# Two layers of cross-attention with shared, routed and gated expert feed-forwards

A Trainium2 kernel in Tile, and a series of changes to it. Each change is traced through the code, then its result is given.

The kernel keeps 2048 tokens of width 256 in `xs`, as 16 tiles of 128 rows, and runs a first attention over 1601 context rows in blocks of four tiles. TensorE forms scores and projections in PSUM banks, ScalarE and VectorE evacuate and normalise them, and GpSimd adds up the rows of exponentials. Each token then goes to two of eight routed experts: `slot` gives its row in the DRAM tensor `rows_in`, where every expert starts at a multiple of 128 rows, and 39 slot tiles pass through `arrive`, `up`, `turn` and `down` into `rows_out`. A second layer gathers those results, attends both ways with the context, interpolates `rows_sub` to the token grid and applies two gated experts before the output is stored. The accesses of each SBUF, PSUM and DRAM tile are tracked, and the waits between engines and DMAs follow from them.

## The inputs

The reference program's inputs, by name, type and shape:

~~~text
x: float32 [1, 2048, 256]
ctx_1024: float32 [1, 1601, 256]
L0_xattn_Wq: float32 [256, 128]
L0_xattn_Wk: float32 [256, 128]
L0_xattn_Wv: float32 [256, 128]
L0_xattn_Wo: float32 [128, 256]
L0_xattn_bo: float32 [256]
L0_xattn_Wfc: float32 [256, 256]
L0_xattn_ln_gamma: float32 [256]
L0_xattn_ln_beta: float32 [256]
L0_ffn_router_w: float32 [8, 256]
L0_ffn_expert_bias: float32 [8]
L0_ffn_w1: float32 [8, 512, 256]
L0_ffn_w3: float32 [8, 512, 256]
L0_ffn_w2: float32 [8, 256, 512]
L0_ffn_sw1: float32 [2, 512, 256]
L0_ffn_sw3: float32 [2, 512, 256]
L0_ffn_sw2: float32 [2, 256, 512]
L1_xattn_Wq_c: float32 [256, 256]
L1_xattn_bq_c: float32 [256]
L1_xattn_Wk_s: float32 [256, 256]
L1_xattn_bk_s: float32 [256]
L1_xattn_Wv_s: float32 [256, 256]
L1_xattn_bv_s: float32 [256]
L1_xattn_Wq_s: float32 [256, 256]
L1_xattn_bq_s: float32 [256]
L1_xattn_Wk_c: float32 [256, 256]
L1_xattn_bk_c: float32 [256]
L1_xattn_Wv_c: float32 [256, 256]
L1_xattn_bv_c: float32 [256]
L1_xattn_Wg: float32 [256, 512]
L1_xattn_bg: float32 [256]
L1_ffn_gate_W: float32 [8, 256]
L1_ffn_expert_W: float32 [8, 256, 256]
L1_ffn_out_W: float32 [256, 256]
~~~

## The kernel

This version passes the check below. Parts that the changes do not touch are left out, as marked.

~~~python
import math
from contextlib import ExitStack
import concourse.bass as bass
import concourse.tile as tile
from concourse import mybir
from concourse.masks import make_identity, make_upper_triangular
from concourse._compat import with_exitstack
F32 = mybir.dt.float32
I32 = mybir.dt.int32
U32 = mybir.dt.uint32
AF = mybir.ActivationFunctionType
ALU = mybir.AluOpType
AX = mybir.AxisListType
PSUM = bass.MemoryType.PSUM
P = 128
S = 2048
SC = 1601
D = 256
DC = D // P
NT = S // P
NCT = (SC + P - 1) // P
SCP = NCT * P
BT = 4
NB = NT // BT
BW = BT * P
HID0 = 128
HID = 512
NHC = HID // P
NSH = 2
NE = 8
NX = NSH + NE
NSLOT = 2 * NT + NE - 1
EPS = 1e-5
TOP_P = 0.3
@with_exitstack
def xattn_ffn_kernel(ctx: ExitStack, tc: tile.TileContext, t: dict, out: bass.AP):
    nc = tc.nc
    def sbuf(stack, name, bufs=1, side="left"):
        return stack.enter_context(tc.tile_pool(name=name, bufs=bufs, side=side, reuse_waits="tile"))
    const = sbuf(ctx, "const")
    ps_s = ctx.enter_context(tc.tile_pool(name="ps_s", bufs=4, space=PSUM))
    ps_m = ctx.enter_context(tc.tile_pool(name="ps_m", bufs=2, space=PSUM))
    ps_t = ctx.enter_context(tc.tile_pool(name="ps_t", bufs=2, space=PSUM))
    def bank(pool):
        return pool.tile([P, 512], F32, name={id(ps_s): "sc", id(ps_m): "mm", id(ps_t): "tp"}[id(pool)])
    def load(pool, name, shape, eng=None):
        w = pool.tile(shape, F32, name=name)
        (eng or nc.sync).dma_start(w, t[name])
        return w
    def load_row(pool, name, n, eng=None):
        w = pool.tile([P, n], F32, name=name)
        (eng or nc.sync).dma_start(w, t[name].partition_broadcast(P))
        return w
    def load_ctxT(pool):
        w = pool.tile([P, DC, SC], F32, name="ctxT")
        for lo in range(0, SC, 512):
            hi = min(lo + 512, SC)
            nc.sync.dma_start(w[:, :, lo:hi], t["ctxT"][:, :, lo:hi])
        return w
    rows_in = tc.dram_tile([NSLOT * P, D], F32, name="rows_in")
    rows_out = tc.dram_tile([NSLOT * P, D], F32, name="rows_out")
    rows_sub = tc.dram_tile([SC, 2 * D], F32, name="rows_sub")
    xs = const.tile([P, NT, D], F32, name="xs")
    tw = const.tile([P, NT, 2], F32, name="tw")
    slot = const.tile([P, 2, NT], U32, name="slot")
    owner = const.tile([P, NSLOT], I32, name="owner")
    zero = const.tile([P, D], F32, name="zero")
    ident = const.tile([P, P], F32, name="ident")
    ones = const.tile([P, P], F32, name="ones")
    fold = {n: const.tile([P, DC, D], F32, name="fold_" + n) for n in ("s", "c")}
    fbias = {n: const.tile([P, DC], F32, name="fbias_" + n) for n in ("s", "c")}
    wvs = const.tile([P, DC, D + 1], F32, name="wv_s")
    ffw = ExitStack()
    ffw_pool = sbuf(ffw, "ffw", 2, "right")
    a0 = ExitStack()
    raw = sbuf(a0, "raw", 1, "right")
    wx0 = sbuf(a0, "wx0")
    x_tiled = t["x"].rearrange("o (n p) d -> p (o n) d", p=P)
    def load_x(b, eng):
        eng.dma_start(xs[:, b * BT : (b + 1) * BT, :], x_tiled[:, b * BT : (b + 1) * BT, :])
    wk0 = load(wx0, "wk0", [P, DC, HID0])
    load_x(0, nc.scalar)
# ... lines 83 to 86 left out
    wv0 = load(wx0, "wv0", [P, DC, HID0])
    load_x(1, nc.sync)
    beta = load_row(wx0, "beta", D)
    wo0 = load(wx0, "wo0", [P, D])
    load_x(2, nc.sync)
    load_x(3, nc.sync)
    gamma = load_row(wx0, "gamma", D)
    rw = load(const, "rw", [P, DC, NE])
    rbias = load_row(const, "rbias", NE)
    def expert(e):
        a = ffw_pool.tile([P, DC, HID], F32, name="ew1")
        nc.sync.dma_start(a, t["ew1"][e])
        g = ffw_pool.tile([P, DC, HID], F32, name="ew3")
        nc.sync.dma_start(g, t["ew3"][e])
        o = ffw_pool.tile([P, NHC, D], F32, name="ew2")
        nc.sync.dma_start(o, t["ew2"][e])
        return a, g, o
# ... lines 104 to 109 left out
    def copy(i, dst, src):
        if i % 2:
            nc.scalar.copy(dst, src)
        else:
            nc.vector.tensor_copy(dst, src)
    def rstd_of(pool, mv, n):
        ve = pool.tile([P, BT], F32, name="ve")[:, :n]
        nc.vector.tensor_scalar(ve, mv[:, :n, 1], EPS, None, ALU.add)
        seed = pool.tile([P, BT], I32, name="seed")[:, :n]
# ... lines 119 to 122 left out
        for k in range(3):
            u = pool.tile([P, BT], F32, name="newton")[:, :n]
            nc.vector.tensor_tensor(u, y, y, ALU.mult)
            nc.vector.tensor_tensor(u, u, ve, ALU.mult)
            new = pool.tile([P, BT], F32, name=f"rstd{k}")[:, :n]
# ... lines 128 to 130 left out
    def shift_of(pool, mv, rs, n):
        nm = pool.tile([P, BT], F32, name="nmean")
        nc.vector.scalar_tensor_tensor(nm[:, :n], mv[:, :n, 0], -1.0, rs, ALU.mult, ALU.mult)
        return nm
    def layernorm(first, n, pool, h, on_act=False):
        st = pool.tile([P, BT, 6], F32, name="st")
        mv = pool.tile([P, BT, 2], F32, name="mv")
        for j in range(n):
            nc.vector.bn_stats(st[:, j, :], xs[:, first + j, :])
            nc.vector.bn_aggr(mv[:, j, :], st[:, j, :])
        rs = rstd_of(pool, mv, n)
        if on_act:
            nm = shift_of(pool, mv, rs, n)
        for j in range(n):
            if on_act:
                nc.scalar.activation(
                    h[:, j, :], xs[:, first + j, :], AF.Identity, bias=nm[:, j : j + 1], scale=rs[:, j : j + 1]
                )
            else:
                nc.vector.tensor_scalar(
                    h[:, j, :], xs[:, first + j, :], mv[:, j, 0:1], rs[:, j : j + 1], ALU.subtract, ALU.mult
                )
        return h
    def turn_block(pool, h, evac):
        for c in range(h.shape[2] // P):
            tp = bank(pool)
            for j in range(BT):
                nc.tensor.transpose(tp[:, j * P : (j + 1) * P], h[:, j, c * P : (c + 1) * P], ident)
            evac(c, tp)
    def turn_pair(pool, h):
        tp = bank(pool)
        for c in range(DC):
            for j in range(2):
                nc.tensor.transpose(
                    tp[:, (c * 2 + j) * P : (c * 2 + j + 1) * P], h[:, j, c * P : (c + 1) * P], ident
                )
        return tp
    def project_T(pool, w, src, first, n, evac):
        for lo in range(first, n, 512):
            hi = min(lo + 512, n)
            for o in range(w.shape[2] // P):
                ps = bank(pool)
                for c in range(DC):
                    nc.tensor.matmul(
                        ps[:, : hi - lo], w[:, c, o * P : (o + 1) * P], src[:, c, lo:hi],
                        start=(c == 0), stop=(c == DC - 1),
                    )
                evac(o, slice(lo, hi), ps[:, : hi - lo])
    def project(pool, w, src, first, end, evac):
        n = w.shape[2]
        for i in range(first, end):
            r = min(P, src.shape[2] - i * P)
            ps = bank(pool)
            for c in range(DC):
                nc.tensor.matmul(
                    ps[:r, :n], src[:, c, i * P : i * P + r], w[:, c, :],
                    start=(c == 0), stop=(c == DC - 1),
                )
            evac(i, r, ps[:r, :n])
    def parts_of(n):
        return [min(P, n - lo) for lo in range(0, n, P)]
    def score_tiles(pools):
        ep, sp = pools
        return ep.tile([P, ep_tiles, 512], F32, name="e"), sp.tile([P, 512], F32, name="m")
    def scores(em, kT, nk, q, w, beta, step=None, first=0, end=None):
        nd = kT.shape[1]
        e, m = em
# ... lines 198 to 213 left out
    def shift_exp(pools, e, m, nk, w, each=None):
# ... lines 215 to 220 left out
        nmx = sp.tile([P, BT, 1], F32, name="nmx")
# ... lines 222 to 241 left out
    def weigh(e, v, nk, j, c, between=None):
        rows = parts_of(nk)
        ov = bank(ps_m)
        for k, r in enumerate(rows):
            if between is not None and k in (3, 8):
                next(between)
            nc.tensor.matmul(
                ov[:c, : D + 1], e[:r, k, j * P : j * P + c], v[:r, k, :], start=(k == 0), stop=(k == len(rows) - 1)
            )
        return ov
    with ExitStack() as ph:
# ... lines 253 to 259 left out
        kT = keep.tile([P, 1, SC], F32, name="kT")
        v = keep.tile([P, NCT, HID0], F32, name="v")
        woT = keep.tile([P, DC, HID0], F32, name="woT")
        wofc = keep.tile([P, D], F32, name="wofc")
        project_T(ps_s, wk0, ctxT, 0, SC, lambda o, cols, ps: nc.scalar.copy(kT[:, o, cols], ps))
        qscale = 1.0 / math.sqrt(HID0)
        def rows_before(b):
            h = layernorm(b * BT, BT, work, once.tile([P, BT, D], F32, name="h"), on_act=True)
            mine = xs[:, b * BT : (b + 1) * BT, :]
            nc.gpsimd.tensor_tensor(mine, mine, beta.unsqueeze(1).to_broadcast([P, BT, D]), ALU.add)
            return h
        def before(b, h):
            hT = work.tile([P, DC, BW], F32, name="hT")
            hbT = work.tile([P, DC, BW], F32, name="hbT")
            def evac(c, tp):
                nc.scalar.copy(hT[:, c, :], tp)
                nc.scalar.activation(hbT[:, c, :], tp, AF.Identity, bias=bo0[:, c : c + 1])
            turn_block(ps_s, h, evac)
            qT = work.tile([P, 1, BW], F32, name="qT")
            project_T(ps_s, wq0, hT, 0, BW, lambda o, cols, ps: nc.scalar.mul(qT[:, o, cols], ps, qscale))
            past = work.tile([P, BT, D], F32, name="past", bufs=3)
# ... lines 281 to 290 left out
        def after(b, oT, rden, past):
            st = sp.tile([P, BT, 6], F32, name="st2")
            mv = sp.tile([P, BT, 2], F32, name="mv2")
# ... lines 294 to 308 left out
            for j in range(BT):
                y, xt = past[:, j, :], xs[:, b * BT + j, :]
                nc.vector.scalar_tensor_tensor(y, y, mv[:, j, 0:1], gamma, ALU.subtract, ALU.mult)
                nc.vector.scalar_tensor_tensor(xt, y, rs[:, j : j + 1], xt, ALU.mult, ALU.add)
        ready = {0: before(0, rows_before(0))}
        tp = bank(ps_m)
# ... lines 315 to 322 left out
        for b in range(NB + 1):
# ... lines 324 to 326 left out
            if b < NB:
                qT, past = ready.pop(b)
                e, m = em = score_tiles(pools)
                scores(em, kT, SC, qT, BW, None)
                acc = sp.tile([P, BW], F32, name="acc")
                def each(r, k0, k1, b=b, e=e, acc=acc):
                    for k in range(k0, k1):
                        if k == 1:
                            add = nc.gpsimd.tensor_tensor(acc, e[:, 0, :], e[:, 1, :], ALU.add)
                            if b == 0:
                                with tc.issue_after(add.ins):
                                    nc.gpsimd.memset(zero, 0.0)
                                nc.sync.dma_start(
                                    rows_in.rearrange("(n p) d -> p n d", p=P),
                                    zero.unsqueeze(1).to_broadcast([P, NSLOT, D]),
                                )
                        elif k:
                            nc.gpsimd.tensor_tensor(acc[:r, :], acc[:r, :], e[:r, k, :], ALU.add)
                between = shift_exp(pools, e, m, SC, BW, each)
                new = (b, e, acc, past)
            if last is None:
# ... lines 348 to 352 left out
            else:
                n, e, acc, past = last
                ov = bank(ps_m)
                for k, r in enumerate(parts_of(SC)):
                    if between is not None and k in (3, 7):
                        next(between)
                    nc.tensor.matmul(ov, v[:r, k, :], e[:r, k, :], start=(k == 0), stop=(k == NCT - 1))
                oT = sp.tile([P, BW], F32, name="oT")
# ... lines 361 to 366 left out
                rden = sp.tile([P, BT], F32, name="rden")
# ... lines 368 to 373 left out
        for q, k, n in (("qc", "ks", "s"), ("kc", "qs", "c")):
            flat = {}
            for name in (q, k):
                w = flat[name] = raw.tile([P, DC, D + 1], F32, name="flat_" + name)
# ... lines 378 to 385 left out
            for c in range(DC):
# ... lines 387 to 393 left out
                if n == "s":
                    nc.scalar.mul(wvs[:, c, D : D + 1], ps[:, D : D + 1], ascale)
            ps = bank(ps_m)
            for c in range(DC):
                for o in range(DC):
# ... lines 399 to 401 left out
                    )
            nc.scalar.mul(fbias[n], ps[:, 0:DC], ascale)
    a0.close()
    rx = ExitStack()
    rwp = sbuf(rx, "rwp")
    routed = []
    for n, src in enumerate(("ew1", "ew3", "ew2")):
        w = rwp.tile([P, NE, HID * DC], F32, name=f"r{src}")
        for e in range(NE):
            nc.sync.dma_start(w[:, e, :], t[src][NSH + e].rearrange("p c h -> p (c h)"))
        routed.append(w.rearrange("p e h -> p (e h)"))
    with ExitStack() as ph:
        keep = sbuf(ph, "f0k", 1, "right")
        work = sbuf(ph, "f0w", 2, "right")
        acts = sbuf(ph, "f0a", 2, "right")
        h = keep.tile([P, NT, D], F32, name="h_f")
        hT = keep.tile([P, DC, S], F32, name="hT_f")
        for b in range(NB):
            hb = layernorm(b * BT, BT, work, h[:, b * BT : (b + 1) * BT, :])
            turn_block(ps_t, hb, lambda c, tp: copy(c, hT[:, c, b * BW : (b + 1) * BW], tp))
        lg_ps = bank(ps_t)[:, : NT * NE].rearrange("p (n e) -> p n e", e=NE)
        for i in range(NT):
# ... lines 424 to 429 left out
        lg = keep.tile(full, F32, name="lg")
        nc.vector.tensor_tensor(lg, lg_ps, rbias.unsqueeze(1).to_broadcast(full), ALU.add)
        mx = keep.tile(full, F32, name="mx")
        ix = keep.tile(full, U32, name="ix")
# ... lines 434 to 436 left out
        ixf = keep.tile([P, NT, 2], F32, name="ixf")
        nc.vector.tensor_copy(ixf, ix[:, :, 0:2])
        def counting(name, n, step):
            i = keep.tile([P, n], I32, name=name + "i")
            nc.gpsimd.iota(i, pattern=[[step, n]], base=0, channel_multiplier=0)
            f = keep.tile([P, n], F32, name=name)
            nc.gpsimd.tensor_copy(f, i)
            return f
        e8 = counting("e8", NE, 1)
        full_at = counting("full_at", NT, P)
        slots = counting("slots", NSLOT, 1)
        before = keep.tile([P, P], F32, name="before")
        make_upper_triangular(nc, before, diag=False)
        carry = keep.tile([P, NE, NT], F32, name="carry")
# ... lines 451 to 453 left out
        hot = [keep.tile(by_e, F32, name=f"hot{k}") for k in range(2)]
# ... lines 455 to 459 left out
        both = keep.tile(by_e, F32, name="both")
# ... lines 461 to 464 left out
        total = keep.tile([P, NE * NT], F32, name="total")
        nc.vector.tensor_copy(total, at_ps[:, 1, :])
        upto = keep.tile(by_e, F32, name="upto")
# ... lines 468 to 470 left out
        some = keep.tile(by_e, F32, name="some")
# ... lines 472 to 474 left out
        ntile = keep.tile([P, NE], F32, name="ntile")
        nc.vector.tensor_reduce(ntile, some, AX.X, ALU.add)
        end = keep.tile([P, NE], F32, name="end")
        nc.vector.tensor_tensor_scan(end, ones[:, 0:NE], ntile, 0.0, ALU.mult, ALU.add)
        first = keep.tile([P, NE], F32, name="first")
        nc.vector.tensor_tensor(first, end, ntile, ALU.subtract)
        nc.vector.tensor_scalar(first, first, float(P), None, ALU.mult)
        at = keep.tile(by_e, F32, name="at")
        nc.vector.tensor_tensor(at.rearrange("p e n -> p (e n)"), upto.rearrange("p e n -> p (e n)"), total, ALU.subtract)
        nc.vector.tensor_tensor(at, at, first.unsqueeze(2).to_broadcast(by_e), ALU.add)
        nc.vector.tensor_tensor(
            at.rearrange("p e n -> p (e n)"), at_ps[:, 0, :], at.rearrange("p e n -> p (e n)"), ALU.add
        )
        place = keep.tile([P, 2, NT], F32, name="place")
        for k in range(2):
            nc.vector.tensor_tensor(hot[k], hot[k], at, ALU.mult)
            nc.vector.tensor_reduce(place[:, k, :], hot[k].rearrange("p e n -> p n e"), AX.X, ALU.add)
        nc.vector.tensor_copy(slot, place)
        past = keep.tile([P, NSLOT, NE], F32, name="past")
        nc.vector.tensor_tensor(
            past, slots.unsqueeze(2).to_broadcast([P, NSLOT, NE]), end.unsqueeze(1).to_broadcast([P, NSLOT, NE]), ALU.is_ge
        )
        ownf = keep.tile([P, NSLOT], F32, name="ownf")
        nc.vector.tensor_reduce(ownf, past, AX.X, ALU.add)
        nc.vector.tensor_scalar(ownf, ownf, float(NE - 1), None, ALU.min)
        nc.vector.tensor_copy(owner, ownf)
        for i in range(NT):
            for k in range(2):
                nc.gpsimd.indirect_dma_start(
                    out=rows_in, out_offset=bass.IndirectOffsetOnAxis(ap=slot[:, k, i : i + 1], axis=0),
                    in_=h[:, i, :], in_offset=None, bounds_check=NSLOT * P - 1,
                )
        e2 = keep.tile([P, NT, 1], F32, name="e2")
        nc.vector.tensor_tensor(e2, mx[:, :, 1:2], mx[:, :, 0:1], ALU.subtract)
        nc.scalar.activation(e2, e2, AF.Exp)
        den = keep.tile([P, NT, 1], F32, name="den2")
        nc.vector.tensor_scalar(den, e2, 1.0, None, ALU.add)
        nc.vector.reciprocal(tw[:, :, 0:1], den)
        nc.vector.tensor_tensor(tw[:, :, 1:2], e2, tw[:, :, 0:1], ALU.mult)
        def hidden(e, b):
            a1, a3, _ = experts[e]
            act = work.tile([P, NHC, BW], F32, name="act")
            for hc in range(NHC):
# ... lines 518 to 525 left out
                sl = acts.tile([P, BW], F32, name="sl")
                nc.scalar.activation(sl, ps[0], AF.Silu)
                nc.vector.tensor_tensor(act[:, hc, :], sl, ps[1], ALU.mult)
            return act
        def outward(e, b, act):
            a2 = experts[e][2]
            for j in range(BT):
                i = b * BT + j
                y = bank(ps_m)[:, 0:D]
                for hc in range(NHC):
                    nc.tensor.matmul(
                        y, act[:, hc, j * P : (j + 1) * P], a2[:, hc, :], start=(hc == 0), stop=(hc == NHC - 1)
                    )
                nc.vector.tensor_tensor(xs[:, i, :], xs[:, i, :], y, ALU.add)
# ... lines 540 to 548 left out
    l1 = ExitStack()
    l1k = sbuf(l1, "l1k", 1, "right")
    w1pool = sbuf(l1, "w1", 1, "right")
    w1 = {}
    raw1 = ExitStack()
    raw1p = sbuf(raw1, "raw1", 1, "right")
    bvs = []
    def second_layer_loads():
        bvs.append(load_row(l1k, "bvs", D))
        w1.update(
            ew=load(raw1p, "ew", [P, 2, DC, D]), ow=load(raw1p, "ow", [P, DC, D]), gw=load(raw1p, "gw", [P, DC, NE]),
# ... lines 560 to 562 left out
        w1["wg1"] = w1pool.tile([P, DC, D], F32, name="wg1")
        nc.sync.dma_start(w1["wg1"], wg[:, 0:DC, :])
        w1["wg2"] = raw1p.tile([P, DC, D], F32, name="wg2")
        nc.sync.dma_start(w1["wg2"], wg[:, DC : 2 * DC, :])
        w1["bvT"] = raw1p.tile([P, DC], F32, name="bvT")
        with nc.allow_non_contiguous_dma(reason="256 elements"):
            nc.sync.dma_start(w1["bvT"], t["bvc"].rearrange("(c p) -> p c", p=P))
        w1["bv"] = load_row(raw1p, "bvc", D)
        return load_ctxT(raw1p)
    with ExitStack() as ph:
        work = sbuf(ph, "r0w", 3)
        in_tiled = rows_in.rearrange("(n p) d -> n p d", p=P)
        out_tiled = rows_out.rearrange("(n p) d -> n p d", p=P)
        def arrive(s):
            r = work.tile([P, D], F32, name="rin")
            nc.sync.dma_start(r, in_tiled[s])
            tp = bank(ps_t)
            for c in range(DC):
                nc.tensor.transpose(tp[:, c * P : (c + 1) * P], r[:, c * P : (c + 1) * P], ident)
            rT = work.tile([P, DC, P], F32, name="rT")
            nc.vector.tensor_copy(rT.rearrange("p c q -> p (c q)"), tp[:, 0:D])
            return rT
        def up(s, rT):
            e = nc.tensor.value_load(owner[0:1, s : s + 1], min_val=0, max_val=NE - 1)
            base = nc.tensor.snap(e * (DC * HID))
            ps = [bank(ps_s) for _ in range(2)]
            for w, p in zip(routed, ps):
                for c in range(DC):
                    nc.tensor.matmul(
                        p, rT[:, c, :], w[:, bass.ds(base + c * HID, HID)], start=(c == 0), stop=(c == DC - 1)
                    )
            sl = work.tile([P, HID], F32, name="rsl")
            nc.scalar.activation(sl, ps[0], AF.Silu)
            act = work.tile([P, HID], F32, name="ract")
            nc.vector.tensor_tensor(act, sl, ps[1], ALU.mult)
            return base, act
        def turn(act):
            tp = bank(ps_t)
            for hc in range(NHC):
                nc.tensor.transpose(tp[:, hc * P : (hc + 1) * P], act[:, hc * P : (hc + 1) * P], ident)
            aT = work.tile([P, NHC, P], F32, name="raT")
            nc.scalar.copy(aT.rearrange("p c q -> p (c q)"), tp)
            return aT
        def down(s, base, aT):
            y = bank(ps_m)[:, 0:D]
            for hc in range(NHC):
                nc.tensor.matmul(
                    y, aT[:, hc, :], routed[2][:, bass.ds(base + hc * D, D)], start=(hc == 0), stop=(hc == NHC - 1)
                )
            r = work.tile([P, D], F32, name="rout")
            nc.vector.tensor_copy(r, y)
            nc.scalar.dma_start(out_tiled[s], r)
        ks = l1k.tile([P, DC, SC], F32, name="ks")
        vs = l1k.tile([P, NCT, D + 1], F32, name="vs")
        kbs = l1k.tile([P, NCT], F32, name="kbs")
        rT = {s: arrive(s) for s in range(2)}
        hid, aTs = {}, {}
        for s in range(NSLOT + 2):
            if s < NSLOT:
                hid[s] = up(s, rT.pop(s))
            if 0 <= s - 1 < NSLOT:
                base, act = hid[s - 1]
                aTs[s - 1] = turn(act)
            if s + 2 < NSLOT:
                rT[s + 2] = arrive(s + 2)
            if 0 <= s - 2 < NSLOT:
                down(s - 2, hid.pop(s - 2)[0], aTs.pop(s - 2))
            if s == 4:
                ctxT = second_layer_loads()
                nc.gpsimd.memset(vs[:, :, D : D + 1], 1.0)
    rx.close()
    keep = sbuf(ctx, "a1k")
    hT = keep.tile([P, DC, S], F32, name="hT_1")
    with ExitStack() as ph:
        keepc = sbuf(ph, "a1c")
        hr = keepc.tile([P, NT, D], F32, name="hr")
        qs = keepc.tile([P, DC, SC], F32, name="qs")
        wvg = keepc.tile([P, DC, 2 * D], F32, name="wvg")
        bvg = keepc.tile([P, 2 * D], F32, name="bvg")
        ewg = w1pool.tile([P, DC, NE + 2 * D], F32, name="ewg")
        sp = sbuf(ph, "a1s", 2)
        eps = [sbuf(ph, "a1e0")]
        ep_tiles = NT
        blocks = [(0, 512), (512, 512), (1024, 256), (1280, SC - 1280)]
        pre = ExitStack()
        prew = sbuf(pre, "a1l", 2)
        gath = sbuf(pre, "a1g", 6)
        fold1 = sbuf(pre, "a1f", 1)
        def ctx_rows(n, r):
            project_T(
                ps_s, fold[n], ctxT, 0, SC,
                lambda o, cols, ps: nc.scalar.activation(
                    r[:, o, cols], ps, AF.Identity, bias=fbias[n][:, o : o + 1], scale=ascale
                ),
            )
        def ctx_values():
            def evac(i, rows, ps):
                nc.scalar.copy(vs[:rows, i, 0:D], ps[:, 0:D])
                nc.scalar.copy(kbs[:rows, i : i + 1], ps[:, D : D + 1])
            for i in range(NCT):
                project(ps_m if i % 2 else ps_s, wvs, ctxT, i, i + 1, evac)
        def turned_square(w, name):
            wT = fold1.tile([P, DC, D], F32, name=name)
            tp = bank(ps_t)
            for o in range(DC):
                for c in range(DC):
                    nc.tensor.transpose(
                        tp[:, (o * DC + c) * P : (o * DC + c + 1) * P], w[:, c, o * P : (o + 1) * P], ident
                    )
            nc.scalar.copy(wT.rearrange("p o d -> p (o d)"), tp)
            return wT
        def fold_weights():
            vT = turned_square(w1["wv"], "vT")
            for c in range(DC):
                ps = bank(ps_m)[:, 0:D]
                for o in range(DC):
                    nc.tensor.matmul(
                        ps, vT[:, o, c * P : (c + 1) * P], w1["wg2"][:, o, :], start=(o == 0), stop=(o == DC - 1)
                    )
                nc.scalar.copy(wvg[:, c, D : 2 * D], ps)
                nc.gpsimd.tensor_copy(wvg[:, c, 0:D], w1["wv"][:, c, :])
            wide = fold1.tile([P, 2, DC, P], F32, name="wide")
            for k, b in enumerate((w1["bvT"], w1["bg"])):
                nc.gpsimd.tensor_copy(wide[:, k, :, :], b.unsqueeze(2).to_broadcast([P, DC, P]))
            ps = bank(ps_m)[:, 0:D]
            for c in range(DC):
                nc.tensor.matmul(ps, wide[:, 0, c, :], w1["wg2"][:, c, :], start=(c == 0), stop=False)
            for c in range(DC):
                nc.tensor.matmul(ps[:, c * P : (c + 1) * P], wide[:, 1, c, :], ident, start=False, stop=(c == DC - 1))
            nc.scalar.copy(bvg[:, D : 2 * D], ps)
            nc.gpsimd.tensor_copy(bvg[:, 0:D], w1["bv"])
            for x, at in ((0, 0), (1, D + NE)):
                eT = turned_square(w1["ew"][:, x, :, :], "eT")
                for c in range(DC):
                    ps = bank(ps_m)[:, 0:D]
                    for o in range(DC):
                        nc.tensor.matmul(
                            ps, eT[:, o, c * P : (c + 1) * P], w1["ow"][:, o, :], start=(o == 0), stop=(o == DC - 1)
                        )
                    nc.scalar.copy(ewg[:, c, at : at + D], ps)
            nc.gpsimd.tensor_copy(ewg[:, :, D : D + NE], w1["gw"])
        ctx_rows("s", ks)
        ctx_rows("c", qs)
        ctx_values()
        fold_weights()
        for b in range(NB):
            for j in range(BT):
                i = b * BT + j
                for k in range(2):
                    g = gath.tile([P, D], F32, name="g")
                    nc.gpsimd.indirect_dma_start(
                        out=g, out_offset=None, in_=rows_out,
                        in_offset=bass.IndirectOffsetOnAxis(ap=slot[:, k, i : i + 1], axis=0),
                        bounds_check=NSLOT * P - 1,
                    )
                    nc.vector.scalar_tensor_tensor(
                        xs[:, i, :], g, tw[:, i, k : k + 1], xs[:, i, :], ALU.mult, ALU.add
                    )
            h = layernorm(b * BT, BT, prew, hr[:, b * BT : (b + 1) * BT, :])
            turn_block(ps_t, h, lambda c, tp: nc.scalar.copy(hT[:, c, b * BW : (b + 1) * BW], tp))
            if b == 0:
                first_em = score_tiles((eps[0], sp))
            scores(first_em, hT, S, qs[:, :, 0:BW], BW, None, first=b * BT, end=(b + 1) * BT)
        pre.close()
        raw1.close()
        eps.append(sbuf(ph, "a1e1"))
        def out_of(n, lo, w, uT, acc):
            cols = parts_of(w)
            dps = bank(ps_s)
            for j, c in enumerate(cols):
                nc.tensor.matmul(dps[:c, j : j + 1], acc[:, j * P : j * P + c], ones[:, 0:1], start=True, stop=True)
            rden = sp.tile([P, BT], F32, name="rden4")
            for c, j0, j1 in [(P, 0, w // P)] + ([(cols[-1], w // P, len(cols))] if w % P else []):
                nc.vector.reciprocal(rden[:c, j0:j1], dps[:c, j0:j1])
            for j, c in enumerate(cols):
# ... lines 738 to 742 left out
                r = sp.tile([P, 2 * D], F32, name="sgrow")
                nc.vector.scalar_tensor_tensor(r[:c, :], ps[:c, :], rden[:c, j : j + 1], bvg[:c, :], ALU.mult, ALU.add)
                nc.sync.dma_start(rows_sub[lo + j * P : lo + j * P + c, :], r[:c, :])
        last = None
        for n_blk, blk in enumerate(blocks + [None]):
            new = between = None
            if blk is not None:
# ... lines 750 to 754 left out
                acc = sp.tile([P, BW], F32, name="acc")
                def each(r, k0, k1, e=e, acc=acc, w=w):
                    for k in range(k0, k1):
                        if k == 1:
                            nc.gpsimd.tensor_tensor(acc[:, :w], e[:, 0, :w], e[:, 1, :w], ALU.add)
                        elif k:
                            nc.gpsimd.tensor_tensor(acc[:, :w], acc[:, :w], e[:, k, :w], ALU.add)
                between = shift_exp(pools, e, m, S, w, each)
                new = (lo, w, e, acc)
            if last is None:
                for _ in between:
                    pass
            else:
                lo, w, e, acc = last
                uT = sp.tile([P, DC, BW], F32, name="uT")
                for d in range(DC):
# ... lines 771 to 777 left out
                    nc.scalar.copy(uT[:, d, :w], ov)
                out_of(blk, lo, w, uT, acc)
            last = new
    with ExitStack() as ph:
        sp = sbuf(ph, "b1s", 2)
        work = sbuf(ph, "b1w", 2)
        ep = sbuf(ph, "b1e", 2)
        ep_tiles = NCT
        fwork = sbuf(ph, "b1f", 2, "right")
        sgp = sbuf(ph, "b1g", 1, "right")
        near = sbuf(ph, "b1n", 3, "right")
        pools = (ep, sp)
        def divided(dst, ov, c, bias):
            rden = sp.tile([P, 1], F32, name="rden")
            nc.vector.reciprocal(rden[:c, :], ov[:c, D : D + 1])
            nc.vector.scalar_tensor_tensor(dst, ov[:c, 0:D], rden[:c, :], bias[:c, :], ALU.mult, ALU.add)
        at = sgp.tile([P, NT], I32, name="at")
        nc.gpsimd.iota(at, pattern=[[P, NT]], base=0, channel_multiplier=1)
        nc.vector.tensor_scalar(at, at, 2.0 * SC, float(SC - S), ALU.mult, ALU.add)
        nc.vector.tensor_scalar(at, at, 0.0, float((SC - 1) * 2 * S), ALU.max, ALU.min)
        near_at = [sgp.tile([P, NT], I32, name=f"near{k}") for k in range(2)]
        nc.vector.tensor_scalar(near_at[0], at, 12, None, ALU.logical_shift_right)
        nc.vector.tensor_scalar(near_at[1], near_at[0], 1.0, float(SC - 1), ALU.add, ALU.min)
        part_i = sgp.tile([P, NT], I32, name="part_i")
        nc.vector.tensor_scalar(part_i, at, 2 * S - 1, None, ALU.bitwise_and)
        share = sgp.tile([P, NT], F32, name="share")
        nc.vector.tensor_copy(share, part_i)
        nc.vector.tensor_scalar(share, share, 1.0 / (2 * S), None, ALU.mult)
        sg = sgp.tile([P, NT, 2 * D], F32, name="sg")
        for i in range(NT):
            got = []
            for k in range(2):
                g = near.tile([P, 2 * D], F32, name=f"near_rows{k}")
                nc.gpsimd.indirect_dma_start(
                    out=g, out_offset=None, in_=rows_sub,
                    in_offset=bass.IndirectOffsetOnAxis(ap=near_at[k][:, i : i + 1].bitcast(U32), axis=0),
                    bounds_check=SC - 1,
                )
                got.append(g)
            lo, hi = got
            nc.gpsimd.tensor_tensor(hi, hi, lo, ALU.subtract)
            nc.gpsimd.tensor_scalar(hi, hi, share[:, i : i + 1], None, ALU.mult)
            nc.gpsimd.tensor_tensor(sg[:, i, :], hi, lo, ALU.add)
            nc.gpsimd.tensor_tensor(xs[:, i, :], xs[:, i, :], sg[:, i, 0:D], ALU.add)
        def divided(dst, ov, c, bias):
            rden = sp.tile([P, 1], F32, name="rden")
            nc.vector.reciprocal(rden[:c, :], ov[:c, D : D + 1])
            nc.vector.scalar_tensor_tensor(dst, ov[:c, 0:D], rden[:c, :], bias[:c, :], ALU.mult, ALU.add)
        wg1 = w1["wg1"]
        todo = []
        rows_of = {}
        def tail(i):
            kept = {}
            pair = [P, 2, D]
            def turn():
                rows = rows_of.pop(i)
                cT = kept["cT"] = work.tile([P, DC, 2 * P], F32, name="cT")
                nc.scalar.copy(cT.rearrange("p c q -> p (c q)"), turn_pair(ps_t, rows))
                dif = kept["dif"] = work.tile(pair, F32, name="cdif")
                nc.vector.tensor_tensor(dif, rows, sg[:, i : i + 2, 0:D], ALU.subtract)
            def gate():
                cT, dif = kept["cT"], kept["dif"]
                ps = bank(ps_t).rearrange("p (j d) -> p j d", d=D)
                for j in range(2):
                    for c in range(DC):
                        nc.tensor.matmul(
                            ps[:, j, :], cT[:, c, j * P : (j + 1) * P], wg1[:, c, :], start=(c == 0), stop=(c == DC - 1)
                        )
                z = work.tile(pair, F32, name="z")
                nc.vector.tensor_tensor(z, ps, sg[:, i : i + 2, D : 2 * D], ALU.add)
                nc.scalar.activation(z, z, AF.Tanh, scale=0.5)
                nc.vector.scalar_tensor_tensor(dif, z, 1.0, dif, ALU.add, ALU.mult)
                xt = xs[:, i : i + 2, :]
                nc.vector.scalar_tensor_tensor(xt, dif, 0.5, xt, ALU.mult, ALU.add)
            return [turn, gate] + gated_experts(i)
        part = [P, 2, NE]
        out_tiled = out.rearrange("o (n p) d -> p (o n) d", p=P)
        def gated_experts(i):
            kept = {}
            def gates():
                h = layernorm(i, 2, fwork, fwork.tile([P, 2, D], F32, name="h"))
                hg = fwork.tile([P, DC, 2 * P], F32, name="hT_g")
                nc.scalar.copy(hg.rearrange("p c q -> p (c q)"), turn_pair(ps_t, h))
                hx = kept["hx"] = fwork.tile([P, 2, NE + 2 * D], F32, name="hx")
                for lo, hi in ((0, D + NE), (D + NE, NE + 2 * D)):
                    for j in range(2):
                        ps = bank(ps_s)[:, : hi - lo]
                        for c in range(DC):
                            nc.tensor.matmul(
                                ps, hg[:, c, j * P : (j + 1) * P], ewg[:, c, lo:hi], start=(c == 0), stop=(c == DC - 1)
                            )
                        nc.scalar.copy(hx[:, j, lo:hi], ps)
                lg = hx[:, :, D : D + NE]
                mx = fwork.tile([P, 2, 1], F32, name="gmx")
                nc.vector.tensor_reduce(mx, lg, AX.X, ALU.max)
                p = fwork.tile(part, F32, name="gp")
                nc.vector.tensor_tensor(p, lg, mx.to_broadcast(part), ALU.subtract)
                nc.scalar.activation(p, p, AF.Exp)
                den = fwork.tile([P, 2, 1], F32, name="gden")
                nc.vector.tensor_reduce(den, p, AX.X, ALU.add)
                nc.vector.reciprocal(den, den)
                nc.vector.tensor_tensor(p, p, den.to_broadcast(part), ALU.mult)
                flag = fwork.tile(part, F32, name="flag")
                nc.vector.tensor_scalar(flag, p, TOP_P, None, ALU.is_gt)
                cnt = fwork.tile([P, 2, 2], F32, name="cnt")
                nc.vector.tensor_reduce(cnt[:, :, 1:2], flag, AX.X, ALU.add)
                nc.vector.tensor_scalar(cnt[:, :, 0:1], cnt[:, :, 1:2], -1.0, float(NE), ALU.mult, ALU.add)
                sc = kept["sc"] = fwork.tile([P, 2, 2], F32, name="gsc")
                nc.vector.tensor_tensor(sc, cnt, p[:, :, 0:2], ALU.mult)
            def mix():
                hx, sc = kept["hx"], kept["sc"]
                for j in range(2):
                    xt = xs[:, i + j, :]
                    for x, at in ((0, 0), (1, D + NE)):
                        nc.vector.scalar_tensor_tensor(
                            xt, hx[:, j, at : at + D], sc[:, j, x : x + 1], xt, ALU.mult, ALU.add
                        )
                nc.sync.dma_start(out_tiled[:, i : i + 2, :], xs[:, i : i + 2, :])
            return [gates, mix]
        def some(n):
            for _ in range(n):
                if todo:
                    todo.pop(0)()
        count = 0
        def step():
            nonlocal count
            count += 1
            if count % 3 == 0:
                some(1)
        last = None
        for b in range(NB + 1):
# ... lines 909 to 917 left out
            else:
                n, e = last
                for j in range(BT):
                    i = n * BT + j
                    if j % 2 == 0:
                        rows_of[i] = work.tile([P, 2, D], F32, name="ob1")
# ... lines 924 to 931 left out
def _laid_out(a):
    import numpy as np
    def rows(m):
        m = m.reshape(m.shape[:-2] + (m.shape[-2] // P, P, m.shape[-1]))
        return np.swapaxes(m, -3, -2)
    def swapped(m):
        return np.swapaxes(m, -1, -2)
    def column(m):
        return m.reshape(-1, P).T
# ... lines 941 to 970 left out
def kernel(**inputs):
# ... lines 972 to 979 left out
    for name, a in laid.items():
        arrays[f"in_{name}_dram"] = a
        aps[name] = nc.dram_tensor(
            f"in_{name}_dram", a.shape, _mybir.dt.from_np(a.dtype), kind="ExternalInput"
        ).ap()
    out = nc.dram_tensor("out_0_dram", (1, S, D), _mybir.dt.float32, kind="ExternalOutput").ap()
# ... lines 986 to 990 left out
~~~

## The check

Each version is built for the chip and then run in the instruction-level simulator with its race detector on. The run must end, and the outputs must be finite and agree with the reference within bounds. A version can fail by a data race (a PSUM bank conflict among them), a semaphore race, a deadlock, NaN or inf, wrong values, a read of memory that it has not written, or a refusal by the build. The simulator fills memory that was never written with NaN and refuses most reads of bytes that still belong to an earlier tile. Tile gives a tile its slot at its first write; tiles of one tag take their slots in the order in which the code first writes them, while other ready work may be reordered; a deadlock over slots is found when the kernel is built.

## Change 1, to the kernel above

~~~diff
--- before.py
+++ after.py
@@ -57,14 +57,15 @@
             hi = min(lo + 512, SC)
             nc.sync.dma_start(w[:, :, lo:hi], t["ctxT"][:, :, lo:hi])
         return w
-    rows_in = tc.dram_tile([NSLOT * P, D], F32, name="rows_in")
-    rows_out = tc.dram_tile([NSLOT * P, D], F32, name="rows_out")
+    rows_in = tc.dram_tile([NSLOT * P, D + 1], F32, name="rows_in")
+    rows_out = tc.dram_tile([2 * S + P, D], F32, name="rows_out")
     rows_sub = tc.dram_tile([SC, 2 * D], F32, name="rows_sub")
     xs = const.tile([P, NT, D], F32, name="xs")
     tw = const.tile([P, NT, 2], F32, name="tw")
     slot = const.tile([P, 2, NT], U32, name="slot")
     owner = const.tile([P, NSLOT], I32, name="owner")
-    zero = const.tile([P, D], F32, name="zero")
+    goes_to = const.tile([P, NSLOT], U32, name="goes_to")
+    zero = const.tile([P, D + 1], F32, name="zero")
     ident = const.tile([P, P], F32, name="ident")
     ones = const.tile([P, P], F32, name="ones")
     fold = {n: const.tile([P, DC, D], F32, name="fold_" + n) for n in ("s", "c")}
@@ -335,10 +336,13 @@
                             add = nc.gpsimd.tensor_tensor(acc, e[:, 0, :], e[:, 1, :], ALU.add)
                             if b == 0:
                                 with tc.issue_after(add.ins):
-                                    nc.gpsimd.memset(zero, 0.0)
+                                    nc.gpsimd.memset(zero[:, 0:D], 0.0)
+                                    nc.gpsimd.iota(
+                                        zero[:, D : D + 1].bitcast(I32), pattern=[[0, 1]], base=2 * S, channel_multiplier=1
+                                    )
                                 nc.sync.dma_start(
                                     rows_in.rearrange("(n p) d -> p n d", p=P),
-                                    zero.unsqueeze(1).to_broadcast([P, NSLOT, D]),
+                                    zero.unsqueeze(1).to_broadcast([P, NSLOT, D + 1]),
                                 )
                         elif k:
                             nc.gpsimd.tensor_tensor(acc[:r, :], acc[:r, :], e[:r, k, :], ALU.add)
@@ -414,10 +418,12 @@
         keep = sbuf(ph, "f0k", 1, "right")
         work = sbuf(ph, "f0w", 2, "right")
         acts = sbuf(ph, "f0a", 2, "right")
-        h = keep.tile([P, NT, D], F32, name="h_f")
+        h = keep.tile([P, NT, D + 1], F32, name="h_f")
+        place_i = keep.tile([P, 2, NT], I32, name="place_i")
+        nc.gpsimd.iota(place_i, pattern=[[S, 2], [P, NT]], base=0, channel_multiplier=1)
         hT = keep.tile([P, DC, S], F32, name="hT_f")
         for b in range(NB):
-            hb = layernorm(b * BT, BT, work, h[:, b * BT : (b + 1) * BT, :])
+            hb = layernorm(b * BT, BT, work, h[:, b * BT : (b + 1) * BT, 0:D])
             turn_block(ps_t, hb, lambda c, tp: copy(c, hT[:, c, b * BW : (b + 1) * BW], tp))
         lg_ps = bank(ps_t)[:, : NT * NE].rearrange("p (n e) -> p n e", e=NE)
         for i in range(NT):
@@ -498,8 +504,9 @@
         nc.vector.tensor_reduce(ownf, past, AX.X, ALU.add)
         nc.vector.tensor_scalar(ownf, ownf, float(NE - 1), None, ALU.min)
         nc.vector.tensor_copy(owner, ownf)
-        for i in range(NT):
-            for k in range(2):
+        for k in range(2):
+            nc.vector.tensor_copy(h[:, :, D : D + 1].bitcast(I32), place_i[:, k, :].unsqueeze(2))
+            for i in range(NT):
                 nc.gpsimd.indirect_dma_start(
                     out=rows_in, out_offset=bass.IndirectOffsetOnAxis(ap=slot[:, k, i : i + 1], axis=0),
                     in_=h[:, i, :], in_offset=None, bounds_check=NSLOT * P - 1,
@@ -572,10 +579,11 @@
     with ExitStack() as ph:
         work = sbuf(ph, "r0w", 3)
         in_tiled = rows_in.rearrange("(n p) d -> n p d", p=P)
-        out_tiled = rows_out.rearrange("(n p) d -> n p d", p=P)
+        with nc.allow_non_contiguous_dma(reason="one element of each row"):
+            nc.sync.dma_start(goes_to, rows_in.rearrange("(n p) d -> p n d", p=P)[:, :, D].bitcast(U32))
         def arrive(s):
             r = work.tile([P, D], F32, name="rin")
-            nc.sync.dma_start(r, in_tiled[s])
+            nc.sync.dma_start(r, in_tiled[s][:, 0:D])
             tp = bank(ps_t)
             for c in range(DC):
                 nc.tensor.transpose(tp[:, c * P : (c + 1) * P], r[:, c * P : (c + 1) * P], ident)
@@ -611,7 +619,10 @@
                 )
             r = work.tile([P, D], F32, name="rout")
             nc.vector.tensor_copy(r, y)
-            nc.scalar.dma_start(out_tiled[s], r)
+            nc.gpsimd.indirect_dma_start(
+                out=rows_out, out_offset=bass.IndirectOffsetOnAxis(ap=goes_to[:, s : s + 1], axis=0),
+                in_=r, in_offset=None, bounds_check=2 * S + P - 1,
+            )
         ks = l1k.tile([P, DC, SC], F32, name="ks")
         vs = l1k.tile([P, NCT, D + 1], F32, name="vs")
         kbs = l1k.tile([P, NCT], F32, name="kbs")
@@ -646,7 +657,8 @@
         blocks = [(0, 512), (512, 512), (1024, 256), (1280, SC - 1280)]
         pre = ExitStack()
         prew = sbuf(pre, "a1l", 2)
-        gath = sbuf(pre, "a1g", 6)
+        gath = sbuf(pre, "a1g", 2)
+        by_token = rows_out[0 : 2 * S, :].rearrange("(k n p) d -> p k n d", k=2, p=P)
         fold1 = sbuf(pre, "a1f", 1)
         def ctx_rows(n, r):
             project_T(
~~~

The change adds a column to `rows_in` that carries each row's destination, has `down` scatter its results into `rows_out` by `goes_to`, and resizes `rows_out` and the `gath` pool. Two things are to be checked: whether each `goes_to` entry is a valid `rows_out` row read after the scatters into `rows_in`, and whether the gather indexed by `slot` reads the `rows_out` rows that hold its tokens' results.

The iota puts `base=2 * S` plus the partition number into column `D` of `zero`, so every row of `rows_in` begins with a destination from 4096 to 4223. In the rows that they write, the scatters replace it with `place_i`, which is `S * k + P * n + p`, 0 to 4095. The load of `goes_to` reads `rows_in` after both in the code, so the tracked write-to-read dependency orders it. `rows_out` has `2 * S + P` = 4224 rows, and every entry is valid.

The gather loop is untouched: it indexes `rows_out` by `slot` under `bounds_check=NSLOT * P - 1`, which is 4991. `first` starts each expert at a multiple of `P`, and counts unrelated to 128 leave on average 64 padding rows per expert, so the padding of the seven experts before the last carries the slots towards row 4540. Slots from 4224 upward lie past the end of `rows_out`, and the check admits them.

Smaller slots fetch wrong rows too, since `down` now stores by token. Wrong values show only when outputs are compared, so the out-of-range gather is met first.

Verdict: it reads memory that it has not written, or goes out of bounds.

Result: the version read memory that it had not written, or went out of bounds.

~~~text
IndexError: indirect indices [4225, 4228, 4229, 4232, 4233, 4235, 4236, 4237, 4241, 4245, 4247, 4248] address outside the 1081344-element indirect tensor and the bounds check lets them through
~~~

## Change 2, to the kernel above

~~~diff
--- before.py
+++ after.py
@@ -414,10 +414,12 @@
         keep = sbuf(ph, "f0k", 1, "right")
         work = sbuf(ph, "f0w", 2, "right")
         acts = sbuf(ph, "f0a", 2, "right")
-        h = keep.tile([P, NT, D], F32, name="h_f")
+        h = keep.tile([P, NT, D + 1], F32, name="h_f")
+        place_i = keep.tile([P, 2, NT], I32, name="place_i")
+        nc.gpsimd.iota(place_i, pattern=[[S, 2], [P, NT]], base=0, channel_multiplier=1)
         hT = keep.tile([P, DC, S], F32, name="hT_f")
         for b in range(NB):
-            hb = layernorm(b * BT, BT, work, h[:, b * BT : (b + 1) * BT, :])
+            hb = layernorm(b * BT, BT, work, h[:, b * BT : (b + 1) * BT, 0:D])
             turn_block(ps_t, hb, lambda c, tp: copy(c, hT[:, c, b * BW : (b + 1) * BW], tp))
         lg_ps = bank(ps_t)[:, : NT * NE].rearrange("p (n e) -> p n e", e=NE)
         for i in range(NT):
~~~

The change widens `h` to `D + 1` columns, has `layernorm` fill columns `0:D`, and adds an integer tile `place_i` filled by an iota. Two things are to be checked: whether `layernorm` and `turn_block` still address `D` columns per tile through the narrower slice of `h`, and whether `h[:, i, :]`, as scattered by `indirect_dma_start`, is fully written and matches the row width of `rows_in`.

`layernorm` receives `h[:, b * BT : (b + 1) * BT, 0:D]`, a view of four token tiles by 256 columns. It writes `h[:, j, :]` of that view and returns it, and `turn_block` makes `h.shape[2] // P` = 2 passes over slices of 128 columns. Only the step from one token tile to the next grows, to 257 elements, and the view carries that step. This place holds.

`indirect_dma_start` takes `in_=h[:, i, :]` from the wide tile, 257 elements per partition. Column 256 is outside the view that `layernorm` fills, the lines outside the diff were written for an `h` of 256 columns, and the iota fills `place_i`, a separate tile. Pool `f0k` opens after earlier pools have closed, so the bytes of that column still belong to an earlier tile. The first scatter, with `i` and `k` both 0, reads them and is refused.

A row of `rows_in` is still 256 wide, so the source does not match its destination either. The source is read before anything is stored, so the unwritten column is met first.

Verdict: it reads memory that it has not written, or goes out of bounds.

Result: the version read memory that it had not written, or went out of bounds.

~~~text
RuntimeError: Attempt to read data for sbuf tensor h_f_1285 (id: 182) accessed memory that's potentially conflicting with
  - e_947 (line 194, id: 147)
~~~

## Change 3, to the kernel above

~~~diff
--- before.py
+++ after.py
@@ -57,14 +57,15 @@
             hi = min(lo + 512, SC)
             nc.sync.dma_start(w[:, :, lo:hi], t["ctxT"][:, :, lo:hi])
         return w
-    rows_in = tc.dram_tile([NSLOT * P, D], F32, name="rows_in")
-    rows_out = tc.dram_tile([NSLOT * P, D], F32, name="rows_out")
+    rows_in = tc.dram_tile([NSLOT * P, D + 1], F32, name="rows_in")
+    rows_out = tc.dram_tile([2 * S + P, D], F32, name="rows_out")
     rows_sub = tc.dram_tile([SC, 2 * D], F32, name="rows_sub")
     xs = const.tile([P, NT, D], F32, name="xs")
     tw = const.tile([P, NT, 2], F32, name="tw")
     slot = const.tile([P, 2, NT], U32, name="slot")
     owner = const.tile([P, NSLOT], I32, name="owner")
-    zero = const.tile([P, D], F32, name="zero")
+    goes_to = const.tile([P, NSLOT], U32, name="goes_to")
+    zero = const.tile([P, D + 1], F32, name="zero")
     ident = const.tile([P, P], F32, name="ident")
     ones = const.tile([P, P], F32, name="ones")
     fold = {n: const.tile([P, DC, D], F32, name="fold_" + n) for n in ("s", "c")}
@@ -335,10 +336,13 @@
                             add = nc.gpsimd.tensor_tensor(acc, e[:, 0, :], e[:, 1, :], ALU.add)
                             if b == 0:
                                 with tc.issue_after(add.ins):
-                                    nc.gpsimd.memset(zero, 0.0)
+                                    nc.gpsimd.memset(zero[:, 0:D], 0.0)
+                                    nc.gpsimd.iota(
+                                        zero[:, D : D + 1].bitcast(I32), pattern=[[0, 1]], base=2 * S, channel_multiplier=1
+                                    )
                                 nc.sync.dma_start(
                                     rows_in.rearrange("(n p) d -> p n d", p=P),
-                                    zero.unsqueeze(1).to_broadcast([P, NSLOT, D]),
+                                    zero.unsqueeze(1).to_broadcast([P, NSLOT, D + 1]),
                                 )
                         elif k:
                             nc.gpsimd.tensor_tensor(acc[:r, :], acc[:r, :], e[:r, k, :], ALU.add)
@@ -414,10 +418,12 @@
         keep = sbuf(ph, "f0k", 1, "right")
         work = sbuf(ph, "f0w", 2, "right")
         acts = sbuf(ph, "f0a", 2, "right")
-        h = keep.tile([P, NT, D], F32, name="h_f")
+        h = keep.tile([P, NT, D + 1], F32, name="h_f")
+        place_i = keep.tile([P, 2, NT], I32, name="place_i")
+        nc.gpsimd.iota(place_i, pattern=[[S, 2], [P, NT]], base=0, channel_multiplier=1)
         hT = keep.tile([P, DC, S], F32, name="hT_f")
         for b in range(NB):
-            hb = layernorm(b * BT, BT, work, h[:, b * BT : (b + 1) * BT, :])
+            hb = layernorm(b * BT, BT, work, h[:, b * BT : (b + 1) * BT, 0:D])
             turn_block(ps_t, hb, lambda c, tp: copy(c, hT[:, c, b * BW : (b + 1) * BW], tp))
         lg_ps = bank(ps_t)[:, : NT * NE].rearrange("p (n e) -> p n e", e=NE)
         for i in range(NT):
@@ -498,8 +504,9 @@
         nc.vector.tensor_reduce(ownf, past, AX.X, ALU.add)
         nc.vector.tensor_scalar(ownf, ownf, float(NE - 1), None, ALU.min)
         nc.vector.tensor_copy(owner, ownf)
-        for i in range(NT):
-            for k in range(2):
+        for k in range(2):
+            nc.vector.tensor_copy(h[:, :, D : D + 1].bitcast(I32), place_i[:, k, :].unsqueeze(2))
+            for i in range(NT):
                 nc.gpsimd.indirect_dma_start(
                     out=rows_in, out_offset=bass.IndirectOffsetOnAxis(ap=slot[:, k, i : i + 1], axis=0),
                     in_=h[:, i, :], in_offset=None, bounds_check=NSLOT * P - 1,
@@ -572,10 +579,11 @@
     with ExitStack() as ph:
         work = sbuf(ph, "r0w", 3)
         in_tiled = rows_in.rearrange("(n p) d -> n p d", p=P)
-        out_tiled = rows_out.rearrange("(n p) d -> n p d", p=P)
+        with nc.allow_non_contiguous_dma(reason="one element of each row"):
+            nc.sync.dma_start(goes_to, rows_in.rearrange("(n p) d -> p n d", p=P)[:, :, D].bitcast(U32))
         def arrive(s):
             r = work.tile([P, D], F32, name="rin")
-            nc.sync.dma_start(r, in_tiled[s])
+            nc.sync.dma_start(r, in_tiled[s][:, 0:D])
             tp = bank(ps_t)
             for c in range(DC):
                 nc.tensor.transpose(tp[:, c * P : (c + 1) * P], r[:, c * P : (c + 1) * P], ident)
@@ -611,7 +619,10 @@
                 )
             r = work.tile([P, D], F32, name="rout")
             nc.vector.tensor_copy(r, y)
-            nc.scalar.dma_start(out_tiled[s], r)
+            nc.gpsimd.indirect_dma_start(
+                out=rows_out, out_offset=bass.IndirectOffsetOnAxis(ap=goes_to[:, s : s + 1], axis=0),
+                in_=r, in_offset=None, bounds_check=2 * S + P - 1,
+            )
         ks = l1k.tile([P, DC, SC], F32, name="ks")
         vs = l1k.tile([P, NCT, D + 1], F32, name="vs")
         kbs = l1k.tile([P, NCT], F32, name="kbs")
@@ -646,7 +657,8 @@
         blocks = [(0, 512), (512, 512), (1024, 256), (1280, SC - 1280)]
         pre = ExitStack()
         prew = sbuf(pre, "a1l", 2)
-        gath = sbuf(pre, "a1g", 6)
+        gath = sbuf(pre, "a1g", 2)
+        by_token = rows_out[0 : 2 * S, :].rearrange("(k n p) d -> p k n d", k=2, p=P)
         fold1 = sbuf(pre, "a1f", 1)
         def ctx_rows(n, r):
             project_T(
@@ -706,17 +718,16 @@
         ctx_values()
         fold_weights()
         for b in range(NB):
+            got = []
+            for k in range(2):
+                g = gath.tile([P, BT, D], F32, name=f"g{k}")
+                nc.sync.dma_start(g, by_token[:, k, b * BT : (b + 1) * BT, :])
+                got.append(g)
             for j in range(BT):
                 i = b * BT + j
-                for k in range(2):
-                    g = gath.tile([P, D], F32, name="g")
-                    nc.gpsimd.indirect_dma_start(
-                        out=g, out_offset=None, in_=rows_out,
-                        in_offset=bass.IndirectOffsetOnAxis(ap=slot[:, k, i : i + 1], axis=0),
-                        bounds_check=NSLOT * P - 1,
-                    )
+                for k, g in enumerate(got):
                     nc.vector.scalar_tensor_tensor(
-                        xs[:, i, :], g, tw[:, i, k : k + 1], xs[:, i, :], ALU.mult, ALU.add
+                        xs[:, i, :], g[:, j, :], tw[:, i, k : k + 1], xs[:, i, :], ALU.mult, ALU.add
                     )
             h = layernorm(b * BT, BT, prew, hr[:, b * BT : (b + 1) * BT, :])
             turn_block(ps_t, h, lambda c, tp: nc.scalar.copy(hT[:, c, b * BW : (b + 1) * BW], tp))
~~~

The change carries each routed row's destination in an extra `rows_in` column, scatters expert results into `rows_out` by token through `goes_to`, and replaces the indirect gathers with plain loads from `by_token`. Two things are to be checked: whether the scatters of each `k` read column `D` of `h` with that `k`'s `place_i` values, and whether every `rows_out` row that `by_token` covers is written before its load.

`place_i` holds `S * k + P * n + p`, at most 4095. For `k` = 0, `nc.vector.tensor_copy` puts plane 0 into column `D` of `h` and 16 scatters read `h[:, i, :]`. The copy for `k` = 1 overwrites bytes those scatters read, so the tracked dependency holds it until all 16 are done, and the next 16 wait for the copy. The Trainium skill's page "VectorE: DVE Perf Modes" gives integers as exact below 2^24, so the values arrive intact.

`slot` sends 4096 token rows to separate rows of `rows_in`, carrying each of 0 to 4095 once; padding rows keep 4096 + p from `zero`. `down` runs for all 39 slot tiles, so every destination is scattered. Within one scatter the indices are unique, as the Trainium skill's page "DMA: Bandwidth & Descriptors" demands: tokens differ, and padding differs by partition. Rows from 4096 upward are written by several scatters, in the order of the tracked writes, and `by_token` stops short of them. `by_token` reads row 2048k + 128n + p, the formula of `place_i`, and its loads follow the 39 scatters by the tracked accesses of `rows_out`. All 4096 rows are written before they are loaded.

Verdict: it passes the check.

Result: the version passed the check.

## Change 4, on top of change 3

~~~diff
--- before.py
+++ after.py
@@ -504,9 +504,8 @@
         nc.vector.tensor_reduce(ownf, past, AX.X, ALU.add)
         nc.vector.tensor_scalar(ownf, ownf, float(NE - 1), None, ALU.min)
         nc.vector.tensor_copy(owner, ownf)
-        for k in range(2):
-            nc.vector.tensor_copy(h[:, :, D : D + 1].bitcast(I32), place_i[:, k, :].unsqueeze(2))
-            for i in range(NT):
+        for i in range(NT):
+            for k in range(2):
                 nc.gpsimd.indirect_dma_start(
                     out=rows_in, out_offset=bass.IndirectOffsetOnAxis(ap=slot[:, k, i : i + 1], axis=0),
                     in_=h[:, i, :], in_offset=None, bounds_check=NSLOT * P - 1,
~~~

The change removes the copy of `place_i` into column `D` of `h` and makes the token tile the outer loop and `k` the inner loop of the scatters into `rows_in`. Two things are to be checked: whether column `D` of `h` is written before `indirect_dma_start` reads `h[:, i, :]`, and whether every `goes_to` entry names the `rows_out` row from which `by_token` reads that result.

`layernorm` fills `h[:, b * BT : (b + 1) * BT, 0:D]`, columns 0 to 255 of the 257 in `h`. In the version it starts from, column `D` is filled by `nc.vector.tensor_copy(h[:, :, D : D + 1].bitcast(I32), place_i[:, k, :].unsqueeze(2))`, the line the diff removes. The iota still fills `place_i`, but that is a separate tile. The first scatter, with `i` and `k` both 0, reads `in_=h[:, i, :]`, 257 elements per partition, the last of which `h` has not written. Pool `f0k` lies over bytes of pools that closed before it, so that element still belongs to an earlier tile and the read is refused.

`goes_to` takes its entries from column `D` of `rows_in`. Padding rows still hold 4096 + p, but a routed row would carry the leftover bytes in place of `S * k + P * n + p`, and a single column serves both `k` of a token. `down` would miss the rows that `by_token` loads, which would harm a chip as well. That load and those scatters come in the next phase, so the read of `h` is met first.

Verdict: it reads memory that it has not written, or goes out of bounds.

Result: the version read memory that it had not written, or went out of bounds.

~~~text
RuntimeError: Attempt to read data for sbuf tensor h_f_1287 (id: 183) accessed memory that's potentially conflicting with
  - e_949 (line 195, id: 148)
~~~
